# A change to a kernel

A Trainium2 kernel in raw Bass. Each change is traced through the code before it is run; then its result is given, and at the end why.

## The inputs

From the reference program:

~~~python
kernel_name = 'mk_conv_seq_d2_conv_nhwc384_r4_8acd6d'
~~~

The reference program's inputs, by name, type and shape:

~~~text
x: float32 [16, 16, 16, 96]
L0_conv_n1_g: float32 [96]
L0_conv_n1_b: float32 [96]
L0_conv_w_in: float32 [96, 192]
L0_conv_b_in: float32 [192]
L0_conv_k_conv: float32 [3, 3, 1, 192]
L0_conv_on_g: float32 [192]
L0_conv_on_b: float32 [192]
L0_conv_w_out: float32 [192, 96]
L0_conv_b_out: float32 [96]
L0_conv_n2_g: float32 [96]
L0_conv_n2_b: float32 [96]
L0_conv_w1: float32 [96, 384]
L0_conv_b1: float32 [384]
L0_conv_w2: float32 [384, 96]
L0_conv_b2: float32 [96]
L1_conv_norm1_scale: float32 [96]
L1_conv_norm1_bias: float32 [96]
L1_conv_Wu: float32 [96, 96]
L1_conv_bu: float32 [96]
L1_conv_Wg: float32 [96, 96]
L1_conv_bg: float32 [96]
L1_conv_A: float32 [96, 96]
L1_conv_norm2_scale: float32 [96]
L1_conv_norm2_bias: float32 [96]
L1_conv_mlp_w1: float32 [96, 384]
L1_conv_mlp_b1: float32 [384]
L1_conv_mlp_w2: float32 [384, 96]
L1_conv_mlp_b2: float32 [96]
~~~

## The kernel

This version passes the check below. Parts that the changes do not touch are left out, as marked.

~~~python
from contextlib import ExitStack
import concourse.bass as bass
from concourse import mybir
F32 = mybir.dt.float32
F32R = mybir.dt.float32r
ALU = mybir.AluOpType
ACT = mybir.ActivationFunctionType
IMAGES, SIDE, D = 16, 16, 96
INNER, HIDDEN, STEPS = 2 * D, 4 * D, 8
DECAY, GAIN = 0.6, 0.4
P = 128
TOKENS = SIDE * SIDE
TILES = IMAGES // 2
TILE = 2 * TOKENS
CHUNKS = TILE // P
HB = INNER - P
HJ = HIDDEN // P
ROW = SIDE + 2
IMG = (SIDE + 1) * ROW
BANK = 512
AT_A = BANK - IMG
AT_B = ROW + 2
TAPS = [(dy, dx) for dy in (-1, 0, 1) for dx in (-1, 0, 1)]
EPS0, EPS1 = 1e-5, 1e-6
QS = 2 * STEPS - 1
SEEDS = 2 * (STEPS - 1)
T_BANK = 0
V_BANK = 6
M1_BANK = (V_BANK, 7, 1)
REC_BANK = (4, 2, 5, 3)
PREP_LHS = 6
PREP_WIN = 11
PREP_WOUT = 15
PREP_BIAS0 = 18
PREP_BROW = 19
PREP_WOC = 22
PREP_W1 = 25
PREP_WUT = 28
PREP_BU = 29
PREP_BG = 30
PREP_ALL = PREP_BG + HJ
COLS = (["n1_g", "n1_b", "b_inA", "b_inB"] + [f"kA{t}" for t in range(9)] + [f"kB{t}" for t in range(9)]
# ... lines 43 to 47 left out
def tile_known(t):
    return not isinstance(t, int) or 0 <= t < TILES
def peeled(i, k):
    return isinstance(i, int) and i == k
def is_last(t):
    return peeled(t, TILES - 1)
def wait(engine, sem, count):
    if not isinstance(count, int) or count > 0:
        engine.wait_ge(sem, count)
def build(nc, x, cols_d, rows_d, w0_d, w1_d, mix_d, ident_d, out):
    x_d = x.rearrange("(t i p) f -> t p i f", i=2, p=P)
    out_d = out.rearrange("(t i p) f -> t p i f", i=2, p=P)
    with ExitStack() as ctx:
        def sb(name, cols, dt=F32, rows=P):
            return ctx.enter_context(nc.sbuf_tensor(name, [rows, cols], dt))
        def sem(name):
            return ctx.enter_context(nc.semaphore(name))
        pA = ctx.enter_context(nc.psum_tensor("pA", [P, 2 * BANK], F32))
        bank = {b: ctx.enter_context(nc.psum_tensor(f"bank{b}", [P, 512], F32)) for b in (0, 1, 4, 5, 6, 7)}
        bank[2], bank[3] = pA[:, 0:BANK], pA[:, BANK:2 * BANK]
# ... lines 68 to 84 left out
        a_i, a_half, wuT, wuai = sb("a_i", D), sb("a_half", D), sb("wuT", D), sb("wuai", D)
        bias = sb("bias", 16)
        brow = sb("brow", D)
        B = {n: bias[:, k:k + 1] for k, n in enumerate(
# ... lines 89 to 95 left out
        st2, var2, rs2, ng2 = sb("st2", 12), sb("var2", 4), sb("rs2", 4), sb("ng2", 4)
        stm, varm, rsm = sb("stm", 12), sb("varm", 4), sb("rsm", 4)
        st3, var3, rs3 = sb("st3", 12), sb("var3", 4), sb("rs3", 4)
        st4, var4, rs4 = sb("st4", 12), sb("var4", 4), sb("rs4", 4)
        power, minus = (sb(n, 4) for n in ("power", "minus"))
        xn1, xn2, xn3, xn4 = (sb(f"xn{k}", CHUNKS * D) for k in (1, 2, 3, 4))
        xc1, xc2, xc3, xc4 = (sb(f"xc{k}", TILE) for k in (1, 2, 3, 4))
        xh1, xh2, xh3, xh4 = (sb(f"xh{k}", TILE, F32R) for k in (1, 2, 3, 4))
        xl1, xl2, xl3, xl4 = (sb(f"xl{k}", TILE, F32R) for k in (1, 2, 3, 4))
        cA = [sb(f"cA{k}", (2 * SIDE + 1) * SIDE) for k in range(2)]
        cB = [sb(f"cB{k}", TOKENS) for k in range(2)]
        local = sb("local", 2 * 2 * INNER)
        mixed = sb("mixed", 2 * 2 * INNER)
        mcA, mcB = sb("mcA", TILE), sb("mcB", TOKENS)
        xb, x2 = sb("xb", CHUNKS * D), sb("x2", CHUNKS * D)
        hid = sb("hid", HJ * TILE)
        th, nu, vh, q, h8 = (sb(n, TILE) for n in ("th", "nu", "vh", "q", "h8"))
        x4, x4b, y = sb("x4", CHUNKS * D), sb("x4b", CHUNKS * D), sb("y", CHUNKS * D)
        hid1 = sb("hid1", HJ * TILE)
        s = {n: sem(n) for n in (
            "cols_loaded", "ident_loaded", "rows_loaded", "w0_loaded", "w0_rest_loaded", "mix_loaded",
            "w1_loaded", "ones_set", "pads_zero", "prep", "prep_psum", "prep_high", "prep_low",
            "x_loaded", "bn1_step", "var1_ready", "ln1_step", "xn1_ready", "trx_done", "x1_split", "x1_lo",
# ... lines 119 to 121 left out
            "hid_psum", "gelu_done", "w2_done", "x3_ready",
            "bn3_step", "var3_ready", "ln3_step", "xn3_ready", "tr3_done", "x3_split", "x3_lo", "ugv_psum",
            "ugv_ready", "bits_set", "seeded", "step_done", "q_ready", "h8_ready", "trh_done", "x4_ready",
            "bn4_step", "var4_ready", "ln4_step", "xn4_ready", "x4b_ready", "tr4_done", "x4_split", "x4_lo",
            "hid1_psum", "gelu1_done", "m2_done", "y_ready", "y_stored")}
        block = ctx.enter_context(nc.Block())
        def x_tile(t):
            return x_all[:, bass.ts(t, CHUNKS * D)]
        def half(h):
            return slice(h * TOKENS, (h + 1) * TOKENS)
        def rec(k, h):
            return bank[REC_BANK[2 * h + k % 2]][0:D, 0:TOKENS]
        def run(engine, body0, body1, turn, head=lambda i: None):
            for i in range(-2, 3):
                body0(i)
            for i in range(3, TILES - 2):
                body0(i)
            for i in range(TILES - 2, TILES + 1):
                body0(i)
                head(i)
            turn()
            body1(1)
            body1(2)
            for i in range(3, TILES - 2):
                body1(i)
            for i in range(TILES - 2, TILES + 2):
                body1(i)
        def ln2_bank(t):
            return bank[1 if t >= TILES - 2 else 0]
        def w_out_bank(t):
            return bank[1 if t >= TILES - 1 else 0]
        def vgu_bank(t):
            return (2, 3, T_BANK) if peeled(t, 0) else M1_BANK
# ... lines 155 to 161 left out
        def image(p, at):
            return p[:, at:at + SIDE * ROW].rearrange("c (r w) -> c r w", w=ROW)[:, :, 0:SIDE]
        @block.sync
        def _(sp):
            sp.dma_start(x_tile(0).rearrange("p (i f) -> p i f", i=2), x_d[0]).then_inc(s["x_loaded"], 16)
            sp.dma_start(w0[:, 0:W0_EARLY], w0_d[:, 0:W0_EARLY]).then_inc(s["w0_loaded"], 16)
            sp.dma_start(w0[:, W0_EARLY:], w0_d[:, W0_EARLY:]).then_inc(s["w0_rest_loaded"], 16)
            def load_x(t):
                sp.wait_ge(s["x_loaded"], 16 * t)
                sp.dma_start(x_tile(t).rearrange("p (i f) -> p i f", i=2), x_d[t]).then_inc(s["x_loaded"], 16)
            load_x(1)
            sp.dma_start(mix[:, :].rearrange("p (k n) -> p k n", k=2),
                         mix_d.rearrange("(k p) n -> p k n", p=P)).then_inc(s["mix_loaded"], 16)
            load_x(2)
            sp.dma_start(w1[:, :], w1_d).then_inc(s["w1_loaded"], 16)
            for t in range(3, TILES):
                load_x(t)
            for t in range(TILES):
                sp.wait_ge(s["y_ready"], t + 1)
                sp.dma_start(out_d[t], y[:, :].rearrange("p (i f) -> p i f", i=2)).then_inc(s["y_stored"], 16)
            sp.wait_ge(s["y_stored"], 16 * TILES)
        @block.gpsimd
        def _(pool):
# ... lines 185 to 189 left out
            pool.wait_ge(s["ones_set"], 3)
            def split_low(lo, v, hi):
                return pool.tensor_tensor(lo[0:D, :], v[0:D, :], hi[0:D, :].bitcast(F32), ALU.subtract)
            def inverse_std(rs, var, step):
                pool.tensor_tensor(rs[:, :], var[:, :], power[:, :], ALU.pow).then_inc(step, 1)
            def minus_mean(ng, st, step):
                pool.tensor_tensor(ng[:, :], st[:, 1:12:3], minus[:, :], ALU.mult).then_inc(step, 1)
            def normalize(xn, v, ng, rs, ready):
                for k in range(CHUNKS):
                    pool.tensor_scalar(xn[:, k * D:(k + 1) * D], v[:, k * D:(k + 1) * D], ng[:, k:k + 1],
                                       rs[:, k:k + 1], ALU.add, ALU.mult).then_inc(ready, 1)
            def add_row(res, v, row, ready):
                pool.tensor_tensor(res.rearrange("p (k c) -> p k c", c=D),
                                   v.rearrange("p (k c) -> p k c", c=D),
                                   row.unsqueeze(1).broadcast_to([P, CHUNKS, D]), ALU.add).then_inc(ready, 1)
            def setup2():
                for count, low, v, high in ((8, w3_l, w3_f, w3_h), (9, m1_l, m1_f, m1_h)):
# ... lines 207 to 209 left out
            def body0(i):
                n, f, c, m, g = i + 2, i + 1, i, i - 1, i - 2
                if tile_known(f):
                    pool.wait_ge(s["x1_split"], 2 * f + 2)
                    wait(pool, s["p_psum"], 2 * f)
                    split_low(xl1, xc1, xh1).then_inc(s["x1_lo"], 1)
                if tile_known(g):
                    add_row(x_tile(g), x2[:, :], rows[:, D:2 * D], s["x2b_ready"])
                if tile_known(n):
                    pool.wait_ge(s["var1_ready"], n + 1)
                    wait(pool, s["xn1_ready"], 4 * n)
                    inverse_std(rs1, var1, s["ln1_step"])
                if tile_known(g):
                    pool.wait_ge(s["x2_split"], 2 * g + 2)
                    wait(pool, s["hid_psum"], 3 * g)
                    split_low(xl2, xc2, xh2).then_inc(s["x2_lo"], 1)
                if tile_known(m):
                    pool.wait_ge(s["varm_ready"], m + 1)
                    inverse_std(rsm, varm, s["lnm_step"])
                    if peeled(i, 1):
                        setup2()
                    pool.wait_ge(s["var2_ready"], m + 1)
                    minus_mean(ng2, st2, s["ln2_step"])
                    inverse_std(rs2, var2, s["ln2_step"])
                    wait(pool, s["tr2_done"], m)
                    pool.wait_ge(s["ln2_step"], 2 * m + 2)
                if tile_known(c):
                    pool.wait_ge(s["x_loaded"], 16 * c + 16)
                    if peeled(i, 0):
                        pool.wait_ge(s["prep"], PREP_BROW)
                    wait(pool, s["x2_ready"], 4 * c)
                    add_row(xb[:, :], x_tile(c), brow[:, :], s["xb_ready"])
                if tile_known(m):
                    normalize(xn2, x2, ng2, rs2, s["xn2_ready"])
            def ln3_std(n):
                if tile_known(n):
                    pool.wait_ge(s["var3_ready"], n + 1)
                    wait(pool, s["xn3_ready"], 4 * n)
                    inverse_std(rs3, var3, s["ln3_step"])
            def ln3_low(f):
                if tile_known(f):
                    pool.wait_ge(s["x3_split"], 2 * f + 2)
                    wait(pool, s["ugv_psum"], 3 * f)
                    split_low(xl3, xc3, xh3).then_inc(s["x3_lo"], 1)
            def head(i):
                if i == TILES - 2:
                    ln3_std(0)
                if i == TILES - 1:
                    ln3_low(0)
                    ln3_std(1)
            def turn():
                body0(TILES + 1)
                ln3_low(1)
                ln3_std(2)
            def body1(i):
                n, f, m = i + 2, i + 1, i - 1
                if tile_known(m):
                    pool.wait_ge(s["var4_ready"], m + 1)
                    wait(pool, s["xn4_ready"], 4 * m)
                    inverse_std(rs4, var4, s["ln4_step"])
                ln3_std(n)
                ln3_low(f)
                if tile_known(m):
                    wait(pool, s["y_ready"], m)
                    add_row(x4b[:, :], x4[:, :], rows[:, 2 * D:3 * D], s["x4b_ready"])
                if tile_known(m) and not is_last(m):
                    pool.wait_ge(s["x4_split"], 2 * m + 2)
                    wait(pool, s["hid1_psum"], 3 * m)
                    split_low(xl4, xc4, xh4).then_inc(s["x4_lo"], 1)
            run(pool, body0, body1, turn, head)
        @block.scalar
        def _(act):
            act.dma_start(cols[:, :], cols_d).then_inc(s["cols_loaded"], 16)
            act.dma_start(ident[:, :], ident_d).then_inc(s["ident_loaded"], 16)
            act.dma_start(rows[:, :], rows_d.broadcast_to([P, 3 * D])).then_inc(s["rows_loaded"], 16)
            def split_high(xc, xh, src, done):
                act.activation(xc, src, ACT.Copy).then_inc(done, 1)
                act.activation(xh, src, ACT.Copy).then_inc(done, 1)
            def setup2():
                act.wait_ge(s["prep"], PREP_BG)
# ... lines 290 to 305 left out
                act.wait_ge(s["prep_high"], 7)
                act.activation(w3_h[0:D, :], w3_f[0:D, :], ACT.Copy).then_inc(s["prep_high"], 1)
                act.activation(m1_h[0:D, :], m1_f[0:D, :], ACT.Copy).then_inc(s["prep_high"], 1)
            def gelu0(g, banks):
                wait(act, s["w2_done"], g)
                for j in range(HJ):
                    act.wait_ge(s["hid_psum"], 3 * g + j + 1)
                    act.activation(hid[:, j * TILE:(j + 1) * TILE], bank[banks[j]][:, :], ACT.Gelu,
                                   bias=B[f"b1_{j}"]).then_inc(s["gelu_done"], 1)
            def split3(f):
                if tile_known(f):
                    act.wait_ge(s["tr3_done"], f + 1)
                    wait(act, s["x3_lo"], f)
                    wait(act, s["ugv_psum"], 3 * f)
                    split_high(xc3[0:D, :], xh3[0:D, :], bank[T_BANK][0:D, :], s["x3_split"])
            def normalize1(n):
                if not tile_known(n):
                    return
                act.wait_ge(s["ln1_step"], n + 1)
                act.wait_ge(s["x_loaded"], 16 * n + 16)
                wait(act, s["trx_done"], n)
                xt = x_tile(n)
                for k in range(CHUNKS):
                    act.activation(xn1[:, k * D:(k + 1) * D], xt[:, k * D:(k + 1) * D], ACT.Copy,
                                   scale=rs1[:, k:k + 1]).then_inc(s["xn1_ready"], 1)
            def first_taps(f):
# ... lines 332 to 338 left out
            def body0(i):
                n, f, m, g = i + 2, i + 1, i - 1, i - 2
                if tile_known(m):
                    for k in range(2):
                        if k == 0:
                            act.wait_ge(s["cT_done"], 2 * m + 2)
                            wait(act, s["mix_done"], 2 * m)
                        act.activation(local[:, k * 384:(k + 1) * 384], bank[4 + k][:, 0:384],
                                       ACT.Copy).then_inc(s["local_ready"], 1)
                if peeled(i, TILES):
                    split3(0)
                if tile_known(f):
                    act.wait_ge(s["trx_done"], f + 1)
                    wait(act, s["x1_lo"], f)
                    wait(act, s["p_psum"], 2 * f)
                    split_high(xc1[0:D, :].rearrange("c (i p a) -> c i a p", i=2, a=2),
                               xh1[0:D, :].rearrange("c (i p a) -> c i a p", i=2, a=2),
                               bank[0][0:D, :].rearrange("c (i a p) -> c i a p", i=2, a=2), s["x1_split"])
                if tile_known(m):
                    wait(act, s["mtr_done"], m)
                    wait(act, s["varm_ready"], m)
                    for a in range(2):
                        act.wait_ge(s["mix_done"], 2 * m + a + 1)
                        act.activation(mixed[:, a * 384:(a + 1) * 384], bank[4 + a][:, 0:384],
                                       ACT.Copy).then_inc(s["mixed_ready"], 1)
                if tile_known(g):
                    act.wait_ge(s["tr2_done"], g + 1)
                    wait(act, s["x2_lo"], g)
                    wait(act, s["hid_psum"], 3 * g)
                    split_high(xc2[0:D, :], xh2[0:D, :], ln2_bank(g)[0:D, :], s["x2_split"])
                if tile_known(m):
                    act.wait_ge(s["mtr_done"], m + 1)
                    wait(act, s["wout_done"], m)
                    act.activation(mcA[:, :], bank[4][:, :], ACT.Copy).then_inc(s["mc_ready"], 1)
                    act.activation(mcB[:, :], bank[5][:, 0:TOKENS], ACT.Copy).then_inc(s["mc_ready"], 1)
                first_w_in = peeled(i, -1)
                if first_w_in:
                    first_taps(f)
                else:
                    normalize1(n)
                if peeled(i, 1):
                    setup2()
                if peeled(i, TILES):
                    evac_ugv(0)
                    for k in range(2):
                        act.wait_ge(s["bits_set"], 2 * k + 2)
                        seed(0, k)
                if tile_known(g) and not is_last(g):
                    gelu0(g, (6, 7, 6))
                if not first_w_in:
                    first_taps(f)
                else:
                    normalize1(n)
            def evac_ugv(c):
                v_bank, g_bank, u_bank = vgu_bank(c)
                act.wait_ge(s["ugv_psum"], 3 * c + 1)
                wait(act, s["seeded"], SEEDS * c)
                act.activation(vh[0:D, :], bank[v_bank][0:D, :], ACT.Identity,
                               bias=B["v_half"][0:D]).then_inc(s["ugv_ready"], 1)
                act.wait_ge(s["ugv_psum"], 3 * c + 2)
                wait(act, s["q_ready"], QS * c)
                act.activation(th[0:D, :], bank[g_bank][0:D, :], ACT.Tanh, bias=B["g_half"][0:D],
                               scale=0.5).then_inc(s["ugv_ready"], 1)
                act.wait_ge(s["ugv_psum"], 3 * c + 3)
                wait(act, s["h8_ready"], c)
                act.activation(nu[0:D, :], bank[u_bank][0:D, :], ACT.Identity, bias=B["u_neg_half"][0:D],
                               scale=-0.5).then_inc(s["ugv_ready"], 1)
                act.wait_ge(s["ugv_ready"], 3 * c + 1)
            def seed(c, k):
                if tile_known(c):
                    for h in range(2):
                        if k != 1:
                            wait(act, s["q_ready"], QS * c + (2 * k - 2 + h if k else h - 1))
                        act.activation(rec(k, h), vh[0:D, half(h)], ACT.Copy).then_inc(s["seeded"], 1)
            def turn():
                seed(0, 2)
                seed(0, 3)
                body0(TILES + 1)
                seed(0, 4)
                split3(1)
                seed(0, 5)
                seed(0, 6)
                gelu0(TILES - 1, M1_BANK)
                act.preload_act_table(ACT.Gelu_apprx_tanh)
            def body1(i):
                f, c, m, g = i + 1, i, i - 1, i - 2
                def gelu(j):
                    if tile_known(g):
                        if j == 0:
                            wait(act, s["m2_done"], g)
                        act.wait_ge(s["hid1_psum"], 3 * g + j + 1)
                        act.activation(hid1[:, j * TILE:(j + 1) * TILE], bank[M1_BANK[j]][:, :],
                                       ACT.Gelu_apprx_tanh, bias=B[f"m1_{j}"]).then_inc(s["gelu1_done"], 1)
                if tile_known(c):
                    evac_ugv(c)
                seed(c, 0)
                seed(c, 1)
                gelu(0)
                gelu(1)
                seed(c, 2)
                gelu(2)
                seed(c, 3)
                split3(f)
                seed(c, 4)
                seed(c, 5)
                seed(c, 6)
                if tile_known(m):
                    act.wait_ge(s["tr4_done"], m + 1)
                    wait(act, s["x4_lo"], m)
                    wait(act, s["hid1_psum"], 3 * m)
                    split_high(xc4[0:D, :], xh4[0:D, :], bank[T_BANK][0:D, :], s["x4_split"])
            act.preload_act_table(ACT.Gelu)
            run(act, body0, body1, turn)
        @block.vector
        def _(dve):
            def pairs(v):
                return [v[:, 2 * a * D:2 * (a + 1) * D].rearrange("p (j c) -> p c j", j=2) for a in range(2)]
            def stats(st, var, sources, width, eps, step, ready, t, between):
                for a, v in enumerate(sources):
                    dve.bn_stats(st[:, 6 * a:6 * a + 6], v).then_inc(step, 1)
                between(0)
                dve.wait_ge(step, 2 * t + 2)
                between(1)
                dve.tensor_scalar(var[:, :], st[:, 2:12:3], 1.0 / width, eps, ALU.mult, ALU.add).then_inc(ready, 1)
            count = [0]
            def prep(instruction):
# ... lines 465 to 473 left out
            def w0s(name, n=P):
                return w0[0:n, W0[name][0]:W0[name][1]]
            def w1s(name, n=P):
                return w1[0:n, W1[name][0]:W1[name][1]]
# ... lines 478 to 526 left out
            def setup1():
                dve.wait_ge(s["w1_loaded"], 16)
                prep(dve.tensor_tensor(a_i[0:D, :], w1s("A", D), ident[0:D, 0:D], ALU.subtract))
                done = scaled(a_half[0:D, :], w1s("A", D), 0.5)
                dve.wait_ge(s["prep_psum"], 5)
                done = prep(dve.tensor_copy(wuT[0:D, :], bank[7][0:D, 0:D]))
                assert done == PREP_WUT
                dve.wait_ge(s["prep_psum"], 6)
                bu = prep(dve.tensor_tensor(B["u"][0:D], bank[6][0:D, 0:1], col("bu", D), ALU.add))
                assert bu == PREP_BU
                prep(dve.tensor_tensor(B["g"][0:D], bank[6][0:D, 1:2], col("bg", D), ALU.add))
                for j in range(HJ):
                    done = prep(dve.tensor_tensor(B[f"m1_{j}"], bank[6][:, 2 + j:3 + j], col(f"m1_{j}"),
                                                  ALU.add))
                assert done == PREP_ALL
            def residual3(e, psum):
                dve.wait_ge(s["x2b_ready"], e + 1)
                dve.wait_ge(s["w2_done"], e + 1)
                dve.tensor_tensor(x_tile(e), psum[:, 0:384], x_tile(e), ALU.add).then_inc(s["x3_ready"], 1)
            def normalize(xn, v, st, rs, ready):
                for k in range(CHUNKS):
                    dve.tensor_scalar(xn[:, k * D:(k + 1) * D], v[:, k * D:(k + 1) * D],
                                      st[:, 3 * k + 1:3 * k + 2], rs[:, k:k + 1],
                                      ALU.subtract, ALU.mult).then_inc(ready, 1)
            def ln3_stats(n, between=lambda h: None):
                dve.wait_ge(s["x3_ready"], n + 1)
                wait(dve, s["ln3_step"], n)
                wait(dve, s["xn3_ready"], 4 * n)
                stats(st3, var3, pairs(x_tile(n)), D, EPS1, s["bn3_step"], s["var3_ready"], n, between)
            def ln3_normalize(n):
                if tile_known(n):
                    dve.wait_ge(s["ln3_step"], n + 1)
                    wait(dve, s["tr3_done"], n)
                    normalize(xn3, x_tile(n), st3, rs3, s["xn3_ready"])
            def head(i):
                if i == TILES - 2:
                    ln3_stats(0)
                if i == TILES - 1:
                    ln3_normalize(0)
                    ln3_stats(1)
            def body0(i):
                n, c, m, e = i + 2, i, i - 1, i - 3
                def tap(k, groups=(0, 1)):
                    if not tile_known(c):
                        return
                    for grp in groups:
                        acc, src = tap_views(c, k)[grp]
                        if k == 1:
                            dve.wait_ge(s["tap0_done"], 2 * c + 1 + grp)
                        else:
                            dve.wait_ge(s["conv_step"], 16 * c + 2 * k - 3 + grp)
                        dve.scalar_tensor_tensor(out=acc, in0=src, scalar=col(f"k{'AB'[grp]}{k}"), in1=acc,
                                                 op0=ALU.mult, op1=ALU.add).then_inc(s["conv_step"], 1)
                if peeled(i, -1):
                    setup_w_in()
                if tile_known(n):
                    dve.wait_ge(s["x_loaded"], 16 * n + 16)
                    wait(dve, s["ln1_step"], n)
                    stats(st1, var1, pairs(x_tile(n)), D, EPS0, s["bn1_step"], s["var1_ready"], n,
                          between=lambda grp: tap(1, [grp]))
                else:
                    tap(1)
                if peeled(i, -1):
                    setup0()
                tap(2)
                tap(3)
                if tile_known(e):
                    residual3(e, bank[7])
                if peeled(i, 1):
                    setup1()
                tap(4)
                if tile_known(m):
                    dve.wait_ge(s["mixed_ready"], 2 * m + 2)
                    wait(dve, s["lnm_step"], m)
                    halves = [mixed[:, a * 2 * INNER:(a + 1) * 2 * INNER].rearrange("p (j c) -> p c j", j=2)
                              for a in range(2)]
                    stats(stm, varm, halves, INNER, EPS0, s["bnm_step"], s["varm_ready"], m,
                          between=lambda grp: tap(5, [grp]))
                else:
                    tap(5)
                tap(6)
# ... lines 608 to 610 left out
                if tile_known(m):
# ... lines 612 to 616 left out
                    for k in range(CHUNKS):
                        dve.scalar_tensor_tensor(out=x2[:, k * D:(k + 1) * D], in0=w_out_bank(m)[:, k * D:(k + 1) * D],
                                                 scalar=rsm[:, 2 * (k % 2) + k // 2:2 * (k % 2) + k // 2 + 1], in1=xb[:, k * D:(k + 1) * D],
                                                 op0=ALU.mult, op1=ALU.add).then_inc(s["x2_ready"], 1)
                    tap(8, [0])
                    wait(dve, s["ln2_step"], 2 * m)
                    dve.wait_ge(s["x2_ready"], 4 * m + 4)
                    stats(st2, var2, pairs(x2), D, EPS0, s["bn2_step"], s["var2_ready"], m,
                          between=lambda grp: tap(8, [1]) if grp else None)
                else:
                    tap(8)
            def step(c, k, halves=(0, 1)):
                if tile_known(c):
                    for h in halves:
                        dve.wait_ge(s["step_done"], SEEDS * c + 2 * k + h + 1)
                        dve.scalar_tensor_tensor(out=q[0:D, half(h)], in0=th[0:D, half(h)], scalar=1.0,
                                                 in1=rec(k, h), op0=ALU.add, op1=ALU.mult)\
                           .then_inc(s["q_ready"], 1)
            def first_q(c):
                dve.wait_ge(s["ugv_ready"], 3 * c + 3)
                dve.scalar_tensor_tensor(out=q[0:D, :], in0=th[0:D, :], scalar=1.0, in1=nu[0:D, :],
                                         op0=ALU.add, op1=ALU.mult).then_inc(s["q_ready"], 1)
            def last_h(c):
                wait(dve, s["trh_done"], c)
                dve.wait_ge(s["q_ready"], QS * c + QS)
                dve.scalar_tensor_tensor(out=h8[0:D, :], in0=nu[0:D, :], scalar=-2.0, in1=q[0:D, :],
                                         op0=ALU.mult, op1=ALU.add).then_inc(s["h8_ready"], 1)
            def turn():
                first_q(0)
                for k in range(3):
                    step(0, k)
                residual3(TILES - 2, bank[7])
                step(0, 3)
                step(0, 4)
                ln3_stats(2, between=lambda h: step(0, 5, [h]))
                step(0, 6)
                last_h(0)
                residual3(TILES - 1, bank[T_BANK])
                ln3_normalize(2)
            def body1(i):
                n, c, m, g = i + 2, i, i - 1, i - 2
                if tile_known(c):
                    first_q(c)
                if tile_known(m):
                    dve.wait_ge(s["trh_done"], m + 1)
                    wait(dve, s["xn4_ready"], 4 * m)
                    wait(dve, s["x4b_ready"], m)
                    dve.tensor_tensor(x4[:, :], bank[T_BANK][:, 0:384], x_tile(m), ALU.add)\
                       .then_inc(s["x4_ready"], 1)
                    wait(dve, s["ln4_step"], m)
                    dve.wait_ge(s["x4_ready"], m + 1)
                    stats(st4, var4, pairs(x4), D, EPS1, s["bn4_step"], s["var4_ready"], m,
                          between=lambda h: step(c, 0, [h]))
                else:
                    step(c, 0)
                step(c, 1)
                if tile_known(n):
                    ln3_stats(n, between=lambda h: step(c, 2, [h]))
                else:
                    step(c, 2)
                step(c, 3)
                if tile_known(m):
                    dve.wait_ge(s["ln4_step"], m + 1)
                    wait(dve, s["tr4_done"], m)
                    normalize(xn4, x4, st4, rs4, s["xn4_ready"])
                step(c, 4)
                if is_last(m):
                    dve.wait_ge(s["x4_split"], 2 * m + 2)
                    dve.wait_ge(s["hid1_psum"], 3 * m)
                    dve.tensor_tensor(xl4[0:D, :], xc4[0:D, :], xh4[0:D, :].bitcast(F32), ALU.subtract)\
                       .then_inc(s["x4_lo"], 1)
                if tile_known(g):
                    dve.wait_ge(s["x4b_ready"], g + 1)
                    wait(dve, s["y_stored"], 16 * g)
                    dve.wait_ge(s["m2_done"], g + 1)
                    dve.tensor_tensor(y[:, :], bank[V_BANK][:, 0:384], x4b[:, :], ALU.add)\
                       .then_inc(s["y_ready"], 1)
                step(c, 5)
                ln3_normalize(n)
                step(c, 6)
                if tile_known(c):
                    last_h(c)
            run(dve, body0, body1, turn, head)
        @block.tensor
        def _(pe):
            def wc0(name, lo=0, hi=None, n=P):
                a, b = W0[name]
                return w0[0:n, a + lo:b if hi is None else a + hi]
            def wc1(name, lo=0, hi=None, n=P):
                a, b = W1[name]
                return w1[0:n, a + lo:b if hi is None else a + hi]
            def setup_bias():
# ... lines 709 to 716 left out
                pe.matmul(bank[5][0:D + 1, 3 * P - HB:3 * P], lhs_bB[0:HB, :], ident[0:HB, 0:HB], start=False,
                          stop=True, skip_group_check=True).then_inc(s["prep_psum"], 1)
                pe.wait_ge(s["w0_rest_loaded"], 16)
                for j in range(HJ):
# ... lines 721 to 731 left out
            def setup1():
                pe.wait_ge(s["w1_loaded"], 16)
                pe.transpose(bank[7][0:D, 0:D], wc1("Wu", n=D), ident[0:D, 0:D]).then_inc(s["prep_psum"], 1)
                pe.matmul(bank[6][0:D, 0:1], wc1("Wu", n=D), col("c3", D), start=True, stop=True)
                pe.matmul(bank[6][0:D, 1:2], wc1("Wg", n=D), col("c3", D), start=True, stop=True)
                for j in range(HJ):
                    last = pe.matmul(bank[6][:, 2 + j:3 + j], wc1("m1", j * P, (j + 1) * P, D), col("c4", D),
                                     start=True, stop=True)
                last.then_inc(s["prep_psum"], 1)
# ... lines 741 to 745 left out
            def transposes(dst, src, done):
                for k in range(CHUNKS):
                    last = pe.transpose(dst[0:D, k * P:(k + 1) * P], src[:, k * D:(k + 1) * D], ident[:, :])
                last.then_inc(done, 1)
            def three_passes(dst, wh, wl, xh, xl, first=True, last=True):
                pe.matmul(dst, wh, xh, start=first, stop=False)
                pe.matmul(dst, wh, xl, start=False, stop=False)
                return pe.matmul(dst, wl, xh, start=False, stop=last)
            def mlp1(g, j, psum):
                if j == 0:
                    pe.wait_ge(s["x2_lo"], g + 1)
                    pe.wait_ge(s["x2_split"], 2 * g + 2)
                    wait(pe, s["gelu_done"], 3 * g)
                w = slice(P * j, P * (j + 1))
                three_passes(psum[:, :], w1_h[0:D, w], w1_l[0:D, w], xh2[0:D, :], xl2[0:D, :])\
                    .then_inc(s["hid_psum"], 1)
            def mlp2(e, j, psum):
                pe.wait_ge(s["gelu_done"], 3 * e + max(j + 1, 2))
                for k in range(CHUNKS):
                    last = pe.matmul(psum[:, k * D:(k + 1) * D],
                                     hid[:, j * TILE + k * P:j * TILE + (k + 1) * P],
                                     wc0("w2", j * D, (j + 1) * D), start=(j == 0 and k == 0),
                                     stop=(j == HJ - 1), skip_group_check=True)
                if j == HJ - 1:
                    last.then_inc(s["w2_done"], 1)
            def ln3_transposes(f):
                pe.wait_ge(s["xn3_ready"], 4 * f + 4)
                if peeled(f, 1):
                    pe.wait_ge(s["ugv_ready"], 3)
                else:
                    wait(pe, s["x4_ready"], f - 1)
                transposes(bank[T_BANK], xn3, s["tr3_done"])
            def ugv(f, k):
                if k == 0:
                    pe.wait_ge(s["x3_lo"], f + 1)
                    pe.wait_ge(s["x3_split"], 2 * f + 2)
                    if peeled(f, 0):
                        pe.wait_ge(s["conv_step"], 16 * TILES)
                    else:
                        wait(pe, s["y_ready"], f - 2)
                w = slice((2, 1, 0)[k] * D, ((2, 1, 0)[k] + 1) * D)
                three_passes(bank[vgu_bank(f)[k]][0:D, :], w3_h[0:D, w], w3_l[0:D, w],
                             xh3[0:D, :], xl3[0:D, :]).then_inc(s["ugv_psum"], 1)
            def ln2_transposes(g):
                pe.wait_ge(s["xn2_ready"], 4 * g + 4)
# ... lines 791 to 796 left out
            def set_bits():
                for k in range(2):
                    if k == 0:
                        pe.wait_ge(s["mc_ready"], 2 * TILES)
                    else:
                        pe.wait_ge(s["ugv_ready"], 2)
                    for h in range(2):
                        pe.matmul(rec(k, h), a_half[0:D, :], xc1[0:D, half(h)], start=True, stop=True)\
                          .then_inc(s["bits_set"], 1)
            def rec_step(c, k):
                if tile_known(c):
                    for h in range(2):
                        pe.wait_ge(s["seeded"], SEEDS * c + 2 * k + h + 1)
                        pe.wait_ge(s["q_ready"], QS * c + max(2 * k + h, 1))
                        pe.matmul(rec(k, h), a_half[0:D, :], q[0:D, half(h)], start=False, stop=True,
                                  skip_group_check=True).then_inc(s["step_done"], 1)
            def w_in(f):
                pe.wait_ge(s["x1_lo"], f + 1)
                pe.wait_ge(s["x1_split"], 2 * f + 2)
                if f == 0:
                    pe.wait_ge(s["prep"], PREP_WIN)
# ... lines 818 to 918 left out
            def turn():
                last = TILES - 1
                rec_step(0, 0)
                mlp2(last - 1, 0, bank[7])
                rec_step(0, 1)
                mlp2(last - 1, 1, bank[7])
                rec_step(0, 2)
                mlp2(last - 1, 2, bank[7])
                ln2_transposes(last)
                rec_step(0, 3)
                ln3_transposes(1)
                rec_step(0, 4)
                mlp1(last, 0, bank[M1_BANK[0]])
                pe.wait_ge(s["x3_ready"], last)
                mlp1(last, 1, bank[M1_BANK[1]])
                rec_step(0, 5)
                mlp1(last, 2, bank[M1_BANK[2]])
                mlp2(last, 0, bank[T_BANK])
                rec_step(0, 6)
                mlp2(last, 1, bank[T_BANK])
                mlp2(last, 2, bank[T_BANK])
                for k in range(3):
                    ugv(1, k)
            def ln4_transposes(m):
                pe.wait_ge(s["xn4_ready"], 4 * m + 4)
                pe.wait_ge(s["x4_ready"], m + 1)
                if tile_known(m + 2):
                    pe.wait_ge(s["x3_split"], 2 * (m + 2) + 2)
                transposes(bank[T_BANK], xn4, s["tr4_done"])
            def body1(i):
                f, c, m, g = i + 1, i, i - 1, i - 2
                def m1(j):
                    if tile_known(g):
                        if j == 0:
                            pe.wait_ge(s["x4_lo"], g + 1)
                            pe.wait_ge(s["x4_split"], 2 * g + 2)
                        if tile_known(c):
                            pe.wait_ge(s["ugv_ready"], 3 * c + j + 1)
                        elif j == 0:
                            pe.wait_ge(s["y_ready"], g)
                        w = slice(P * j, P * (j + 1))
                        three_passes(bank[M1_BANK[j]][:, :], m1_h[0:D, w], m1_l[0:D, w],
                                     xh4[0:D, :], xl4[0:D, :]).then_inc(s["hid1_psum"], 1)
                def m2(j):
                    if tile_known(g):
                        pe.wait_ge(s["gelu1_done"], 3 * g + j + 1)
                        for k in range(CHUNKS):
                            last = pe.matmul(bank[V_BANK][:, k * D:(k + 1) * D],
                                             hid1[:, j * TILE + k * P:j * TILE + (k + 1) * P],
                                             wc1("m2", j * D, (j + 1) * D), start=(j == 0 and k == 0),
                                             stop=(j == HJ - 1), skip_group_check=True)
                        if j == HJ - 1:
                            last.then_inc(s["m2_done"], 1)
                if tile_known(m):
                    pe.wait_ge(s["h8_ready"], m + 1)
                    if peeled(m, 0):
                        pe.wait_ge(s["x3_ready"], TILES)
                    else:
                        pe.wait_ge(s["x4_split"], 2 * m)
                    for k in range(CHUNKS):
                        last = pe.transpose(bank[T_BANK][:, k * D:(k + 1) * D], h8[0:D, k * P:(k + 1) * P],
                                            ident[0:D, 0:D])
                    last.then_inc(s["trh_done"], 1)
                m1(0)
                m1(1)
                rec_step(c, 0)
                m1(2)
                rec_step(c, 1)
                if tile_known(f):
                    ln3_transposes(f)
                m2(0)
                rec_step(c, 2)
                m2(1)
                rec_step(c, 3)
                if is_last(m):
                    ln4_transposes(m)
                m2(2)
                rec_step(c, 4)
                if tile_known(m) and not is_last(m):
                    ln4_transposes(m)
                rec_step(c, 5)
                if tile_known(f):
                    ugv(f, 0)
                rec_step(c, 6)
                if tile_known(f):
                    ugv(f, 1)
                    ugv(f, 2)
            run(pe, body0, body1, turn)
VECTORS = {
# ... lines 1008 to 1010 left out
def kernel(**inputs):
# ... lines 1012 to 1016 left out
    def put(name, v):
        cols[:len(v), COLS.index(name)] = v
# ... lines 1019 to 1055 left out
    args = [nc.dram_tensor(f"in_{n}", v.shape, F32, kind="ExternalInput").ap() for n, v in arrays.items()]
    out = nc.dram_tensor("out", (IMAGES * P, 2 * D), F32, kind="ExternalOutput").ap()
# ... lines 1058 to 1061 left out
~~~

## The check

Each version is built for the chip and then run in the instruction-level simulator with its race detector on. The run must end, and the outputs must be finite and agree with the reference within bounds. A version can fail by a data race, a semaphore race, a deadlock, NaN or inf, wrong values, a read of memory that it has not written, or a refusal by the build. The simulator fills memory that was never written with NaN and refuses most reads of bytes that still belong to an earlier tile.

## Change 1, to the kernel above

~~~diff
--- before.py
+++ after.py
@@ -99,7 +99,7 @@
         st4, var4, rs4 = sb("st4", 12), sb("var4", 4), sb("rs4", 4)
         power, minus = (sb(n, 4) for n in ("power", "minus"))
         xn1, xn2, xn3, xn4 = (sb(f"xn{k}", CHUNKS * D) for k in (1, 2, 3, 4))
-        xc1, xc2, xc3, xc4 = (sb(f"xc{k}", TILE) for k in (1, 2, 3, 4))
+        xc1, xc2 = (sb(f"xc{k}", TILE) for k in (1, 2))
         xh1, xh2, xh3, xh4 = (sb(f"xh{k}", TILE, F32R) for k in (1, 2, 3, 4))
         xl1, xl2, xl3, xl4 = (sb(f"xl{k}", TILE, F32R) for k in (1, 2, 3, 4))
         cA = [sb(f"cA{k}", (2 * SIDE + 1) * SIDE) for k in range(2)]
@@ -109,7 +109,8 @@
         mcA, mcB = sb("mcA", TILE), sb("mcB", TOKENS)
         xb, x2 = sb("xb", CHUNKS * D), sb("x2", CHUNKS * D)
         hid = sb("hid", HJ * TILE)
-        th, nu, vh, q, h8 = (sb(n, TILE) for n in ("th", "nu", "vh", "q", "h8"))
+        th, nu, vh, q = ([sb(f"{n}{k}", TILE) for k in range(2)] for n in ("th", "nu", "vh", "q"))
+        h8 = sb("h8", TILE)
         x4, x4b, y = sb("x4", CHUNKS * D), sb("x4b", CHUNKS * D), sb("y", CHUNKS * D)
         hid1 = sb("hid1", HJ * TILE)
         s = {n: sem(n) for n in (
@@ -246,20 +247,13 @@
                     pool.wait_ge(s["var3_ready"], n + 1)
                     wait(pool, s["xn3_ready"], 4 * n)
                     inverse_std(rs3, var3, s["ln3_step"])
-            def ln3_low(f):
-                if tile_known(f):
-                    pool.wait_ge(s["x3_split"], 2 * f + 2)
-                    wait(pool, s["ugv_psum"], 3 * f)
-                    split_low(xl3, xc3, xh3).then_inc(s["x3_lo"], 1)
             def head(i):
                 if i == TILES - 2:
                     ln3_std(0)
                 if i == TILES - 1:
-                    ln3_low(0)
                     ln3_std(1)
             def turn():
                 body0(TILES + 1)
-                ln3_low(1)
                 ln3_std(2)
             def body1(i):
                 n, f, m = i + 2, i + 1, i - 1
@@ -268,14 +262,9 @@
                     wait(pool, s["xn4_ready"], 4 * m)
                     inverse_std(rs4, var4, s["ln4_step"])
                 ln3_std(n)
-                ln3_low(f)
                 if tile_known(m):
                     wait(pool, s["y_ready"], m)
                     add_row(x4b[:, :], x4[:, :], rows[:, 2 * D:3 * D], s["x4b_ready"])
-                if tile_known(m) and not is_last(m):
-                    pool.wait_ge(s["x4_split"], 2 * m + 2)
-                    wait(pool, s["hid1_psum"], 3 * m)
-                    split_low(xl4, xc4, xh4).then_inc(s["x4_lo"], 1)
             run(pool, body0, body1, turn, head)
         @block.scalar
         def _(act):
@@ -317,7 +306,7 @@
                     act.wait_ge(s["tr3_done"], f + 1)
                     wait(act, s["x3_lo"], f)
                     wait(act, s["ugv_psum"], 3 * f)
-                    split_high(xc3[0:D, :], xh3[0:D, :], bank[T_BANK][0:D, :], s["x3_split"])
+                    act.activation(xh3[0:D, :], bank[T_BANK][0:D, :], ACT.Copy).then_inc(s["x3_split"], 1)
             def normalize1(n):
                 if not tile_known(n):
                     return
@@ -392,16 +381,16 @@
             def evac_ugv(c):
                 v_bank, g_bank, u_bank = vgu_bank(c)
                 act.wait_ge(s["ugv_psum"], 3 * c + 1)
-                wait(act, s["seeded"], SEEDS * c)
-                act.activation(vh[0:D, :], bank[v_bank][0:D, :], ACT.Identity,
+                wait(act, s["seeded"], SEEDS * (c - 1))
+                act.activation(vh[c % 2][0:D, :], bank[v_bank][0:D, :], ACT.Identity,
                                bias=B["v_half"][0:D]).then_inc(s["ugv_ready"], 1)
                 act.wait_ge(s["ugv_psum"], 3 * c + 2)
-                wait(act, s["q_ready"], QS * c)
-                act.activation(th[0:D, :], bank[g_bank][0:D, :], ACT.Tanh, bias=B["g_half"][0:D],
+                wait(act, s["q_ready"], QS * (c - 1))
+                act.activation(th[c % 2][0:D, :], bank[g_bank][0:D, :], ACT.Tanh, bias=B["g_half"][0:D],
                                scale=0.5).then_inc(s["ugv_ready"], 1)
                 act.wait_ge(s["ugv_psum"], 3 * c + 3)
-                wait(act, s["h8_ready"], c)
-                act.activation(nu[0:D, :], bank[u_bank][0:D, :], ACT.Identity, bias=B["u_neg_half"][0:D],
+                wait(act, s["h8_ready"], 2 * (c - 1))
+                act.activation(nu[c % 2][0:D, :], bank[u_bank][0:D, :], ACT.Identity, bias=B["u_neg_half"][0:D],
                                scale=-0.5).then_inc(s["ugv_ready"], 1)
                 act.wait_ge(s["ugv_ready"], 3 * c + 1)
             def seed(c, k):
@@ -409,7 +398,7 @@
                     for h in range(2):
                         if k != 1:
                             wait(act, s["q_ready"], QS * c + (2 * k - 2 + h if k else h - 1))
-                        act.activation(rec(k, h), vh[0:D, half(h)], ACT.Copy).then_inc(s["seeded"], 1)
+                        act.activation(rec(k, h), vh[c % 2][0:D, half(h)], ACT.Copy).then_inc(s["seeded"], 1)
             def turn():
                 seed(0, 2)
                 seed(0, 3)
@@ -441,12 +430,12 @@
                 split3(f)
                 seed(c, 4)
                 seed(c, 5)
-                seed(c, 6)
                 if tile_known(m):
                     act.wait_ge(s["tr4_done"], m + 1)
                     wait(act, s["x4_lo"], m)
                     wait(act, s["hid1_psum"], 3 * m)
-                    split_high(xc4[0:D, :], xh4[0:D, :], bank[T_BANK][0:D, :], s["x4_split"])
+                    act.activation(xh4[0:D, :], bank[T_BANK][0:D, :], ACT.Copy).then_inc(s["x4_split"], 1)
+                seed(c, 6)
             act.preload_act_table(ACT.Gelu)
             run(act, body0, body1, turn)
         @block.vector
@@ -558,6 +547,18 @@
                     dve.wait_ge(s["ln3_step"], n + 1)
                     wait(dve, s["tr3_done"], n)
                     normalize(xn3, x_tile(n), st3, rs3, s["xn3_ready"])
+            def ln3_low(f):
+                if tile_known(f):
+                    dve.wait_ge(s["x3_split"], f + 1)
+                    wait(dve, s["ugv_psum"], 3 * f)
+                    dve.tensor_tensor(xl3[0:D, :], bank[T_BANK][0:D, :], xh3[0:D, :].bitcast(F32), ALU.subtract)\
+                       .then_inc(s["x3_lo"], 1)
+            def ln4_low(m):
+                if tile_known(m):
+                    dve.wait_ge(s["x4_split"], m + 1)
+                    wait(dve, s["hid1_psum"], 3 * m)
+                    dve.tensor_tensor(xl4[0:D, :], bank[T_BANK][0:D, :], xh4[0:D, :].bitcast(F32), ALU.subtract)\
+                       .then_inc(s["x4_lo"], 1)
             def head(i):
                 if i == TILES - 2:
                     ln3_stats(0)
@@ -592,6 +593,8 @@
                 tap(3)
                 if tile_known(e):
                     residual3(e, bank[7])
+                if peeled(i, TILES):
+                    ln3_low(0)
                 if peeled(i, 1):
                     setup1()
                 tap(4)
@@ -629,18 +632,20 @@
                 if tile_known(c):
                     for h in halves:
                         dve.wait_ge(s["step_done"], SEEDS * c + 2 * k + h + 1)
-                        dve.scalar_tensor_tensor(out=q[0:D, half(h)], in0=th[0:D, half(h)], scalar=1.0,
+                        dve.scalar_tensor_tensor(out=q[c % 2][0:D, half(h)], in0=th[c % 2][0:D, half(h)], scalar=1.0,
                                                  in1=rec(k, h), op0=ALU.add, op1=ALU.mult)\
                            .then_inc(s["q_ready"], 1)
             def first_q(c):
                 dve.wait_ge(s["ugv_ready"], 3 * c + 3)
-                dve.scalar_tensor_tensor(out=q[0:D, :], in0=th[0:D, :], scalar=1.0, in1=nu[0:D, :],
+                dve.scalar_tensor_tensor(out=q[c % 2][0:D, :], in0=th[c % 2][0:D, :], scalar=1.0, in1=nu[c % 2][0:D, :],
                                          op0=ALU.add, op1=ALU.mult).then_inc(s["q_ready"], 1)
             def last_h(c):
                 wait(dve, s["trh_done"], c)
-                dve.wait_ge(s["q_ready"], QS * c + QS)
-                dve.scalar_tensor_tensor(out=h8[0:D, :], in0=nu[0:D, :], scalar=-2.0, in1=q[0:D, :],
-                                         op0=ALU.mult, op1=ALU.add).then_inc(s["h8_ready"], 1)
+                for h in range(2):
+                    dve.wait_ge(s["q_ready"], QS * c + QS - 1 + h)
+                    dve.scalar_tensor_tensor(out=h8[0:D, half(h)], in0=nu[c % 2][0:D, half(h)], scalar=-2.0,
+                                             in1=q[c % 2][0:D, half(h)], op0=ALU.mult, op1=ALU.add)\
+                       .then_inc(s["h8_ready"], 1)
             def turn():
                 first_q(0)
                 for k in range(3):
@@ -649,12 +654,12 @@
                 step(0, 3)
                 step(0, 4)
                 ln3_stats(2, between=lambda h: step(0, 5, [h]))
+                ln3_low(1)
                 step(0, 6)
                 last_h(0)
                 residual3(TILES - 1, bank[T_BANK])
-                ln3_normalize(2)
             def body1(i):
-                n, c, m, g = i + 2, i, i - 1, i - 2
+                n, f, c, m, g = i + 2, i + 1, i, i - 1, i - 2
                 if tile_known(c):
                     first_q(c)
                 if tile_known(m):
@@ -669,22 +674,18 @@
                           between=lambda h: step(c, 0, [h]))
                 else:
                     step(c, 0)
+                ln3_normalize(f)
                 step(c, 1)
-                if tile_known(n):
-                    ln3_stats(n, between=lambda h: step(c, 2, [h]))
-                else:
-                    step(c, 2)
-                step(c, 3)
+                step(c, 2)
                 if tile_known(m):
                     dve.wait_ge(s["ln4_step"], m + 1)
                     wait(dve, s["tr4_done"], m)
                     normalize(xn4, x4, st4, rs4, s["xn4_ready"])
+                step(c, 3)
+                if tile_known(n):
+                    ln3_stats(n)
+                ln3_low(f)
                 step(c, 4)
-                if is_last(m):
-                    dve.wait_ge(s["x4_split"], 2 * m + 2)
-                    dve.wait_ge(s["hid1_psum"], 3 * m)
-                    dve.tensor_tensor(xl4[0:D, :], xc4[0:D, :], xh4[0:D, :].bitcast(F32), ALU.subtract)\
-                       .then_inc(s["x4_lo"], 1)
                 if tile_known(g):
                     dve.wait_ge(s["x4b_ready"], g + 1)
                     wait(dve, s["y_stored"], 16 * g)
@@ -692,7 +693,7 @@
                     dve.tensor_tensor(y[:, :], bank[V_BANK][:, 0:384], x4b[:, :], ALU.add)\
                        .then_inc(s["y_ready"], 1)
                 step(c, 5)
-                ln3_normalize(n)
+                ln4_low(m)
                 step(c, 6)
                 if tile_known(c):
                     last_h(c)
@@ -778,7 +779,6 @@
             def ugv(f, k):
                 if k == 0:
                     pe.wait_ge(s["x3_lo"], f + 1)
-                    pe.wait_ge(s["x3_split"], 2 * f + 2)
                     if peeled(f, 0):
                         pe.wait_ge(s["conv_step"], 16 * TILES)
                     else:
@@ -808,7 +808,7 @@
                     for h in range(2):
                         pe.wait_ge(s["seeded"], SEEDS * c + 2 * k + h + 1)
                         pe.wait_ge(s["q_ready"], QS * c + max(2 * k + h, 1))
-                        pe.matmul(rec(k, h), a_half[0:D, :], q[0:D, half(h)], start=False, stop=True,
+                        pe.matmul(rec(k, h), a_half[0:D, :], q[c % 2][0:D, half(h)], start=False, stop=True,
                                   skip_group_check=True).then_inc(s["step_done"], 1)
             def w_in(f):
                 pe.wait_ge(s["x1_lo"], f + 1)
@@ -933,6 +933,7 @@
                 mlp1(last, 1, bank[M1_BANK[1]])
                 rec_step(0, 5)
                 mlp1(last, 2, bank[M1_BANK[2]])
+                pe.wait_ge(s["x3_lo"], 2)
                 mlp2(last, 0, bank[T_BANK])
                 rec_step(0, 6)
                 mlp2(last, 1, bank[T_BANK])
@@ -943,7 +944,7 @@
                 pe.wait_ge(s["xn4_ready"], 4 * m + 4)
                 pe.wait_ge(s["x4_ready"], m + 1)
                 if tile_known(m + 2):
-                    pe.wait_ge(s["x3_split"], 2 * (m + 2) + 2)
+                    pe.wait_ge(s["x3_lo"], m + 3)
                 transposes(bank[T_BANK], xn4, s["tr4_done"])
             def body1(i):
                 f, c, m, g = i + 1, i, i - 1, i - 2
@@ -951,7 +952,6 @@
                     if tile_known(g):
                         if j == 0:
                             pe.wait_ge(s["x4_lo"], g + 1)
-                            pe.wait_ge(s["x4_split"], 2 * g + 2)
                         if tile_known(c):
                             pe.wait_ge(s["ugv_ready"], 3 * c + j + 1)
                         elif j == 0:
@@ -969,17 +969,18 @@
                                              stop=(j == HJ - 1), skip_group_check=True)
                         if j == HJ - 1:
                             last.then_inc(s["m2_done"], 1)
-                if tile_known(m):
-                    pe.wait_ge(s["h8_ready"], m + 1)
+                m1(0)
+                if tile_known(m):
                     if peeled(m, 0):
                         pe.wait_ge(s["x3_ready"], TILES)
                     else:
-                        pe.wait_ge(s["x4_split"], 2 * m)
+                        pe.wait_ge(s["x4_lo"], m)
                     for k in range(CHUNKS):
+                        if k % 2 == 0:
+                            pe.wait_ge(s["h8_ready"], 2 * m + 1 + k // 2)
                         last = pe.transpose(bank[T_BANK][:, k * D:(k + 1) * D], h8[0:D, k * P:(k + 1) * P],
                                             ident[0:D, 0:D])
                     last.then_inc(s["trh_done"], 1)
-                m1(0)
                 m1(1)
                 rec_step(c, 0)
                 m1(2)
~~~

### Trace

1. The diff, in order.
 - SBUF: `xc3` and `xc4` go. `th`, `nu`, `vh`, `q` become two buffers each, and `h8` stays single.
 - Pool: `ln3_low` and the x4 low split are removed.
 - Scalar: `split3` and the x4 evacuation write only `xh`, so `x3_split` and `x4_split` count 1 per tile. `evac_ugv` and `seed` index by `c % 2` with older waits. `seed(c, 6)` moves behind the x4 evacuation.
 - Vector: new `ln3_low` and `ln4_low` read bank 0. `last_h` runs in halves, so `h8_ready` counts 2 per tile. `ln3_normalize(f)` replaces `ln3_normalize(n)`, and the stats and xn4 work move.
 - Tensor: split waits are dropped or become `x3_lo`/`x4_lo` waits. A wait is added before `mlp2(last, 0, ...)`. `m1(0)` moves ahead of the h8 transposes, which wait per half.

2. Space. Two 2 KiB buffers go and four come, so growth is 4 KiB per partition. The total cannot be formed, because some declarations are left out.

3. Does `evac_ugv(c)` overwrite a live buffer?
 - `vh[c % 2]` was last read by `seed(c-2, 6)`. With 14 seeds per tile, the last makes `seeded` 14(c-1), the value waited for.
 - `th[c % 2]` was last read by `step(c-2, 6)`, where `q_ready` reaches 15(c-1).
 - `nu[c % 2]` was last read by the second half of `last_h(c-2)`, where `h8_ready` reaches 2(c-1).
 - For c=0 and c=1 the counts are at most 0, `wait` skips them, and both buffers are fresh. For c=7 the counts are 84, 90 and 12, all exact.

4. Is `q[c % 2]` free at `first_q(c)`? The matmuls of tile c-2 read it. DVE waited for every one through `step_done` in `step`. `last_h(c-2)` is covered through `ugv_ready` 3c+3, since the scalar engine waited for `h8_ready` 2(c-1) before nu. Every printed use, `rec_step` included, takes the index.

5. Halves of h8.
 - `q_ready` for tile c goes 1 for `first_q`, then 2k+h+2 for step k. Step 6 therefore gives 14 and 15, which equals `QS - 1 + h`.
 - PE chunks k=0,1 cover columns 0 to 255 and wait for 2m+1. Chunks 2,3 wait for 2m+2.
 - The overwrite of `h8` waits for `trh_done` c, signalled by the last of four in-order transposes.

6. Rec banks. `seed(c, 0)` waits for 15c-1 and 15c, which are the reads of banks 4 and 5 by step 6 of c-1. `seed(c, 1)` has no wait, but its banks 2 and 3 were last read by step 5, earlier than that. `seed(c, 6)` still waits for 15c+10 and 15c+11, the step-4 reads. Moving it later cannot lose an order.

7. New PSUM reads. `ln3_low` and `ln4_low` each take one tensor from PSUM and one from SBUF. The Trainium skill allows VectorE only one PSUM tensor input, and that is kept. It also says two engines in one bank and quadrant at once collide, reads included. DVE waits for `x3_split` f+1 or `x4_split` m+1, attached to the ACT read, so the two reads are apart.

8. Can PE overwrite bank 0 during the DVE reads?
 - Turn: `ln3_transposes(1)`, ACT split, `ln3_low(1)`, and then PE waits for `x3_lo` 2 before `mlp2(last, 0, bank[T_BANK])`. The new wait covers exactly the new reader.
 - Tile 0: `ugv(0, 2)` writes bank 0 behind `ugv(0, 0)`, which waits for `x3_lo` 1.
 - body1(i): the h8 transposes wait for `x4_lo` m, which is `ln4_low(m-1)`. For m=0 they wait for `x3_ready` 8, after `residual3(7)`.
 - `ln3_transposes(f)` waits for `x4_ready` f-1 = m+1. `ln4_transposes(m)` waits for `x3_lo` m+3 = f+1. At m=5 that is 8; at m=6 there is no f, and `x4_ready` 7 suffices.

9. Are the dropped split waits still implied? The chain is xh3 write, `x3_split`, DVE wait, DVE subtract, `x3_lo`, PE. The same holds for x4 in `m1`. Rewrites of xh and xl wait for `ugv_psum` 3f or `hid1_psum` 3m, so the old operands have been consumed. All printed waits on the two split semaphores use the new scale. Any in the omitted PE body cannot be checked.

10. Does ln3 still run once per tile? `head` gives tile 0. Tile 1 lies in omitted lines, as the turn's wait for `xn3_ready` 8 presupposes. `turn` drops tile 2, and body1(1) now does f=2, through f=7 in body1(6). `ln3_stats(3)` in body1(1) waits for `xn3_ready` 12, met by the preceding `ln3_normalize(2)`. So st3 is not overwritten early, and no wait faces its own future. Its `ln3_step` 3 comes from the pool's turn.

11. Is there a cycle in body1(4), with c=4, f=5, m=3, g=2?
 - PE `m1(0)` wants `x4_lo` 3 (DVE body1(3)) and `ugv_ready` 13 (start of ACT body1(4)).
 - DVE then gives x4, step 0, xn3 for 5, and steps 1 and 2. PE does the tr3 transposes after rec 1. DVE normalises xn4 before step 3.
 - ACT does `split3(5)` after seed 3. DVE `ln3_low(5)` follows step 3 and needs only that. PE's ln4 transposes after rec 4 need `x3_lo` 6, available before DVE step 4.
 - ACT waits for `tr4_done` 4 after seed 5, then releases seed 6. PE reaches rec 5 without seed 6. DVE `ln4_low(3)` sits between steps 5 and 6 and needs `x4_split` 4, issued before seed 6. The order is acyclic.

12. Ends.
 - body1(8): m=7, g=6. PE `m1(0)` waits for `x4_lo` 7 and `y_ready` 6, both from body1(7). PE transposes ln4(7) before `m2(2)`. DVE then stores y(6), and `ln4_low(7)` wants `hid1_psum` 21, already given by m1(2).
 - body1(9): m1 wants `x4_lo` 8 and `y_ready` 7, both satisfied.
 - Turn: `ln3_low(1)` needs ACT past seed(0,4), which needs only earlier q values. PE's wait for `x3_lo` 2 comes after rec 5, so step 5 can finish.

13. `ln3_low(0)` in body0(8) follows `residual3(5)`. It waits for ACT's `split3(0)`, which precedes ACT's mixed copies. The passing order therefore already needs `tr3_done` 1 before `mixed_ready` 16, and DVE asks for it before its own wait on that value. Where PE issues these transposes is left out. Their printed needs, `xn3_ready` 4 among them, come from earlier DVE work.

14. Pool. With the low splits gone it waits var4, var3, then `y_ready` m. DVE's y(m-1) needs the previous body's `x4b_ready`, so there is no cycle. `x4b` is added before DVE rewrites x4, through its wait for `x4b_ready` m.

15. Weighing. No fault was found. The riskiest new access is the DVE read of bank 0 in `ln3_low(1)` against the last `mlp2`; `pe.wait_ge(s["x3_lo"], 2)` closes it. What remains is the unseen PE body and the space total. The forecast is a pass.

Verdict before the run: it passes the check (chance of passing: 88 in 100).

### Result

The version passed the check. It also gave the right result on a Trainium2 chip.

## Why change 1 passed

A near version failed with a data race:

~~~text
RaceCondition: Single-core race (core 0)
WRITE(q) without proper synchronization with prior op READ(q) which is DVE instruction #307, but this WRITE is only synchronized with DVE instructions through #306.
Prior Instruction I-1712 : DVE TensorScalarPtr wait:S[q_ready]>=14 out=[dt.float32@h8_set:[[512, 96], [1, 256]]] in=[dt.float32@nu0_set:[[512, 96], [1, 256]], -2, dt.float32@q_set:[[512, 96], [1, 256]]] op0=AluOpType.mult reverse0=False op1=AluOpType.add reverse1=False apply_transpose=False is_tensor_scalar_addr=False is_scalar_tensor_tensor=True is_tensor_tensor_scan=False negate_second_output=False  update:S[h8_ready]++1
[cut]
~~~

From that version to this one (the hunks that bear on the fault; one other is left out):

~~~diff
--- before.py
+++ after.py
@@ -110,6 +110,6 @@
         xb, x2 = sb("xb", CHUNKS * D), sb("x2", CHUNKS * D)
         hid = sb("hid", HJ * TILE)
-        th, nu, vh = ([sb(f"{n}{k}", TILE) for k in range(2)] for n in ("th", "nu", "vh"))
-        q, h8 = sb("q", TILE), sb("h8", TILE)
+        th, nu, vh, q = ([sb(f"{n}{k}", TILE) for k in range(2)] for n in ("th", "nu", "vh", "q"))
+        h8 = sb("h8", TILE)
         x4, x4b, y = sb("x4", CHUNKS * D), sb("x4b", CHUNKS * D), sb("y", CHUNKS * D)
         hid1 = sb("hid1", HJ * TILE)
@@ -633,10 +633,10 @@
                     for h in halves:
                         dve.wait_ge(s["step_done"], SEEDS * c + 2 * k + h + 1)
-                        dve.scalar_tensor_tensor(out=q[0:D, half(h)], in0=th[c % 2][0:D, half(h)], scalar=1.0,
+                        dve.scalar_tensor_tensor(out=q[c % 2][0:D, half(h)], in0=th[c % 2][0:D, half(h)], scalar=1.0,
                                                  in1=rec(k, h), op0=ALU.add, op1=ALU.mult)\
                            .then_inc(s["q_ready"], 1)
             def first_q(c):
                 dve.wait_ge(s["ugv_ready"], 3 * c + 3)
-                dve.scalar_tensor_tensor(out=q[0:D, :], in0=th[c % 2][0:D, :], scalar=1.0, in1=nu[c % 2][0:D, :],
+                dve.scalar_tensor_tensor(out=q[c % 2][0:D, :], in0=th[c % 2][0:D, :], scalar=1.0, in1=nu[c % 2][0:D, :],
                                          op0=ALU.add, op1=ALU.mult).then_inc(s["q_ready"], 1)
             def last_h(c):
@@ -645,5 +645,5 @@
                     dve.wait_ge(s["q_ready"], QS * c + QS - 1 + h)
                     dve.scalar_tensor_tensor(out=h8[0:D, half(h)], in0=nu[c % 2][0:D, half(h)], scalar=-2.0,
-                                             in1=q[0:D, half(h)], op0=ALU.mult, op1=ALU.add)\
+                                             in1=q[c % 2][0:D, half(h)], op0=ALU.mult, op1=ALU.add)\
                        .then_inc(s["h8_ready"], 1)
             def turn():
~~~

The easiest place to break is the reuse of `q` across tiles. The change lets ACT run a tile ahead: `wait(act, s["h8_ready"], 2 * (c - 1))` asks nothing of `last_h` for c=1.

The near version kept one `q`. The message's prior read waits for `q_ready` >= 14 and reads `nu0` and `q`, so it is the first half of `last_h(0)`. The unsynchronized write is not named; it is likely `first_q(1)`. Its only wait, `ugv_ready` 6, implied no completed `last_h(0)`, and nothing later on DVE waited for `h8_ready`. In the starting kernel, `wait(act, s["h8_ready"], c)` before `nu` was written closed this.

With `q[c % 2]`, `first_q(1)` writes the other buffer. Buffer 0 is next written by `first_q(2)`, which waits for `ugv_ready` 9. ACT's third evacuation of tile 2 comes after `h8_ready` 2, which both halves of `last_h(0)` must supply.

The deciding rule is the message's: a write must be synchronized with the earlier read, even on one engine.

The trace in hindsight. The forecast was right. Step 4 decided it: `last_h(c-2)` is ordered before `first_q(c)` through `ugv_ready` 3c+3 and `h8_ready` 2(c-1). Step 5's count 14 for the first half agrees with the wait in the message. Step 15 ranked the bank 0 read in `ln3_low(1)` as riskiest, while the near version broke on `q`, which step 4 had closed. Steps 9, 10 and 13 leaned on left-out PE or DVE lines, and step 2 left the space total open; the pass settles those doubts for this build and check.

To carry over. When waits are relaxed from the previous tile to the one before it because buffers became double, check every buffer those waits protected indirectly, here `q` behind the `h8_ready` wait for `nu`, and double it too or keep its order, even for two instructions of one engine.
